# A change to a kernel

A Trainium2 kernel in raw Bass. Each change is traced through the code before it is run; then its result is given, and at the end why.

## The inputs

From the reference program:

~~~python
kernel_name = 'mk_flamingo_gated_d1_seqx_r8_ec2f2a'
~~~

The reference program's inputs, by name, type and shape:

~~~text
x: float32 [32, 56, 512]
ctx_4096: float32 [32, 1500, 512]
mask_SxS2_bk0: bool [56, 1500]
g_xattn: float32 [1]
g_ffn: float32 [1]
L0_xattn_w_q: float32 [512, 512]
L0_xattn_w_k: float32 [128, 512]
L0_xattn_w_v: float32 [128, 512]
L0_xattn_w_out: float32 [512, 512]
L0_ffn_gate_w: float32 [513, 3]
L0_ffn_gate_b: float32 [3]
L0_ffn_w1: float32 [3, 512, 512]
L0_ffn_b1: float32 [3, 512]
L0_ffn_w2: float32 [3, 512, 512]
L0_ffn_b2: float32 [3, 512]
~~~

## The kernel

This version passes the check below. Parts that the changes do not touch are left out, as marked.

~~~python
from contextlib import ExitStack
import concourse.bass as bass
from concourse import mybir
ALU = mybir.AluOpType
ACT = mybir.ActivationFunctionType
AX = mybir.AxisListType
F32 = mybir.dt.float32
BF16 = mybir.dt.bfloat16
I32 = mybir.dt.int32
U8 = mybir.dt.uint8
F16 = mybir.dt.float16
U32 = mybir.dt.uint32
P = 128
WIN = 32
S = P // WIN
LN_EPS = 1e-5
BIG = 1e30
LN_SCALE = 1024.0
TOP_SCALE = 2.0 ** 14
EXPONENT = 0x7F800000
# ... lines 21 to 30 stand in the diff
    + [("norms_down", 6, "prep")]
)
LEAD_PLAN = (
    [("norms_q", 2, "next"), ("xT0", 0, "next"), ("xT1", 1, "next"), ("Q0", 3, "next"), ("Q1", 6, "next")]
    + [("ctxT", 6, "next"), ("K", 7, "next"), ("V", 4, "next")]
)
BANK = {item: bank for item, bank, _ in PLAN + LEAD_PLAN}
def flamingo_block(nc, x, ctx_rows, mask, g_attn, g_ffn, wq, wk, wv, wo, gate_w, gate_r, gate_b, w1, b1, w2, b2, out):
    TOK, DM = x.shape
    NBATCH, KEYS, _ = ctx_rows.shape
    NQ = TOK // NBATCH
    U = 2 * NQ
    DUOS = TOK // (2 * U)
    NB = NBATCH // DUOS
    KC = DM // P
    NG, DH, HG = 8, 16, 4
    J = NG // S
    HP = HG // 2
    OC = S * DH + S
    NE = 3
# ... lines 51 to 56 left out
    def in_turn(turn, bank, before=None):
        n = 0
        for item, b, kind in (LEAD_PLAN if turn == "lead" else PLAN):
# ... lines 60 to 63 left out
    class Turn:
        def __init__(self, kind, D):
            self.kind, self.D = kind, D
            self.this, self.next, self.prev = (present(k, kind) for k in ("this", "next", "prev"))
        def before(self, item, bank=None):
            bank = BANK[item] if item else bank
            at = in_turn(self.kind, bank, item) if item else 0
            if self.kind == "lead":
                return at
            at += in_turn("lead", bank)
            if self.kind == "first":
                return at
            at += in_turn("first", bank)
            if self.kind == "mid":
                return (self.D - 1) * in_turn("mid", bank) + at
            at += (DUOS - 2) * in_turn("mid", bank)
            if self.kind == "last":
                return at
            return at + in_turn("last", bank)
    def over_turns(eng, body):
        body(Turn("lead", -1))
        body(Turn("first", 0))
        with eng.Fori(1, DUOS - 1) as D:
            body(Turn("mid", D))
        body(Turn("last", DUOS - 1))
        body(Turn("tail", DUOS))
    WINDOWS = KEYS // WIN
    OVERLAP = (WINDOWS + 1) * WIN - KEYS
    assert 0 < OVERLAP < WIN
    x_v = x.rearrange("(n u p) d -> n p u d", u=2, p=U)
    out_v = out.rearrange("(n u p) d -> n p u d", u=2, p=U)
    ctx_v = ctx_rows.rearrange("(n b) k d -> n b k d", b=NB)
    with ExitStack() as stack:
# ... lines 97 to 100 left out
        bank = [stack.enter_context(nc.psum_tensor(f"bank{i}", [P, 512], F32)) for i in range(8)]
        WQ, W1, W2 = 0, KC, KC + NE * KC
        CHUNKS = KC + 2 * NE * KC
        w_slots = sb("w_slots", [P, CHUNKS + 2, DM])
        wk_sb = sb("wk_sb", [P, KC, P])
        wv_sb = sb("wv_sb", [P, KC, P])
        wo_sb = sb("wo_sb", [P, HG, DM])
        w_split = w_slots[:].bitcast(F16).rearrange("p c (s n) -> p c s n", s=2)
        b1_sb = sb("b1_sb", [P, NE, KC])
# ... lines 110 to 113 left out
        N_Q, N_W1, N_ACT, N_W2, NORMS = 0, 2, 2 + NE, 2 + 2 * NE, 2 + 3 * NE
        sq = sb("sq", [P, NORMS])
        sq_all = sb("sq_all", [P, NORMS])
        root = sb("root", [P, NORMS])
        scale = sb("scale", [P, NORMS])
        unscale = sb("unscale", [P, NORMS])
        un_q = sb("un_q", [P, 2])
        un_up = sb("un_up", [P, NE + 1])
# ... lines 122 to 127 left out
        ident = sb("ident", [P, P])
        pair_ident = sb("pair_ident", [NQ, U], BF16)
# ... lines 130 to 140 left out
        ends = sb("ends", [NQ, 3])
        row_any = sb("row_any", [NQ, 1])
        row_any_bf = sb("row_any_bf", [NQ, 1], BF16)
        alive = sb("alive", [U, 1])
        verdict = sb("verdict", [1, 8])
        verdict_i = sb("verdict_i", [1, 2], I32)
        bias_win = sb("bias_win", [NQ, WIN], BF16)
        ctx_sb = sb("ctx_sb", [P, DM])
# ... lines 149 to 151 left out
        x_sb = sb("x_sb", [U, 2, DM])
        ln1_st = sb("ln1_st", [U, 2, 6])
        ln1_mv = sb("ln1_mv", [U, 2, 2])
        ln1_r = sb("ln1_r", [U, 3, 2])
        xn = sb("xn", [U, 2, DM])
        xnT = sb("xnT", [P, 2, 2, KC, U], F16)
        QT = sb("QT", [P, NB, HG, NQ])
        top = sb("top", [U, NB, HP * J * S])
        probs = sb("probs", [U, NB, HP * J * S, WIN])
        PT = sb("PT", [P, NB, HP * J, U])
# ... lines 162 to 164 left out
        OT = sb("OT", [P, 2, HG, 2, NQ])
# ... lines 166 to 203 left out
        wo_loaded = sem("wo_loaded")
        w1_loaded = sem("w1_loaded")
        norms_summed = sem("norms_summed")
        norm_step = sem("norm_step")
        norms_ready = sem("norms_ready")
        roots_ready = sem("roots_ready")
        scales_ready = sem("scales_ready")
        w_hi = sem("w_hi")
        w_lo = sem("w_lo")
# ... lines 213 to 217 left out
        w2_loaded = sem("w2_loaded")
# ... lines 219 to 221 left out
        mask_step = sem("mask_step")
        ends_ready = sem("ends_ready")
        ends_turned = sem("ends_turned")
        verdict_ready = sem("verdict_ready")
        row_any_ready = sem("row_any_ready")
        alive_turned = sem("alive_turned")
        alive_ready = sem("alive_ready")
        bias_ready = sem("bias_ready")
        gains_ready = sem("gains_ready")
        ctx_loaded = sem("ctx_loaded")
        ctx_read = sem("ctx_read")
        x_loaded = sem("x_loaded")
# ... lines 234 to 237 left out
        ln1_rstd = sem("ln1_rstd")
        xn_ready = sem("xn_ready")
# ... lines 240 to 264 left out
        g_dve = sem("g_dve")
# ... lines 266 to 268 left out
        def full(eng, turn, item):
            eng.wait_ge(bank_full[BANK[item]], turn.before(item) + 1)
            return bank_free[BANK[item]]
        def taken(eng, turn, item):
            eng.wait_ge(bank_free[BANK[item]], turn.before(item) + 1)
        G_PE = 3 + 3 * NB
        G_ACT = 1 + 2 * NB
        G_DVE = 3 + 6 * NB
        def carried(eng):
            eng.sem_inc(waits_carried, 1)
        def general(eng, flag, D, body):
            with eng.If(flag > 0):
                with eng.Fori(0, WINDOWS) as c:
                    body(D * (WINDOWS + 1) + c, c * WIN, False)
                body(D * (WINDOWS + 1) + WINDOWS, LAST, True)
        @block.sync
        def _(sp):
            sp.dma_start(mask_sb[:], mask).then_inc(mask_loaded, 16)
            sp.dma_start(x_sb[:], x_v[0]).then_inc(x_loaded, 16)
# ... lines 288 to 319 stand in the diff
                        for b in range(NB):
                            sp.dma_start(g_ctx[WIN * b:WIN * (b + 1), :],
                                         ctx_v[D, b, bass.ds(first_key, WIN), :]).then_inc(g_loaded, 16)
                    general(sp, flag, D, window)
                if turn.prev:
                    sp.wait_ge(y_ready, 2 * D)
# ... lines 326 to 332 stand in the diff
            steps = [0]
            g = nc.gpsimd
            def norm_one(N):
                pool.wait_ge(ln1_mean, 2 * N + 2)
                g.tensor_tensor(ln1_r[:, 0, :], ln1_mv[:, :, 1], eps_col[:], ALU.add).then_inc(ln1_step, 1)
                pool.wait_ge(ln1_step, 2 * N + 1)
                g.tensor_tensor(ln1_r[:, 1, :], ln1_r[:, 0, :], minus_half[0:U, 0:2], ALU.pow).then_inc(ln1_step, 1)
                pool.wait_ge(ln1_step, 2 * N + 2)
                g.tensor_tensor(ln1_r[:, 2, :], ln1_r[:, 1, :], alive[:].broadcast_to([U, 2]), ALU.mult).then_inc(ln1_rstd, 1)
            def roots(n, a, b):
                pool.wait_ge(norms_ready, n + 1)
                g.tensor_tensor(root[:, a:b], sq_all[:, a:b], minus_half[:, a:b], ALU.pow).then_inc(roots_ready, 1)
# ... lines 345 to 384 left out
            def body(turn):
                D = turn.D
                def finish(u):
                    taken(pool, turn, f"dn{NE * u + NE - 1}")
                    g.tensor_tensor(y[:, u, :], y[:, u, :], b2_sum[:, u, :], ALU.add).then_inc(y_ready, 1)
                if turn.next and turn.kind != "lead":
                    norm_one(D + 1)
                if turn.kind == "first":
                    roots(1, N_W1, N_W2)
                if turn.this:
                    for u in range(2):
                        pool.wait_ge(sums_inverted, 2 * D + u + 1)
                        for b in (2 * u, 2 * u + 1):
                            last = g.tensor_tensor(On[:, b],
                                                   O_sb[:, b, :, 0:S * DH].rearrange("p t (s d) -> p t s d", s=S),
                                                   O_rec[:, b].unsqueeze(3).broadcast_to([U, HP * J, S, DH]), ALU.mult)
                        last.then_inc(on_ready, 1)
                if turn.prev:
                    pool.wait_ge(coef_ready, D)
                    for u in range(2):
                        for e in range(NE):
                            n = 10 * (D - 1) + 5 * u + 2 * e
                            g.tensor_tensor((b2_part if e else b2_sum)[:, u, :], b2_sb[:, e, :],
                                            coef[:, u, e:e + 1].broadcast_to([U, DM]), ALU.mult).then_inc(b2_step, 1)
                            if e == 0:
                                pool.wait_ge(b2_step, n + 1)
                            else:
                                pool.wait_ge(b2_step, n)
                                g.tensor_tensor(b2_sum[:, u, :], b2_sum[:, u, :], b2_part[:, u, :], ALU.add).then_inc(b2_step, 1)
                                pool.wait_ge(b2_step, n + 1)
                    finish(0)
                if turn.this:
                    for u in range(2):
                        pool.wait_ge(ln2_mean, 2 * D + u + 1)
                        g.tensor_tensor(ln2_r[:, u, 0:1], ln2_mv[:, u, 1:2], eps_col[:, 0:1], ALU.add).then_inc(ln2_step, 1)
                        pool.wait_ge(ln2_step, 2 * D + u + 1)
                        g.tensor_tensor(ln2_r[:, u, 1:2], ln2_r[:, u, 0:1], minus_half[0:U, 0:1], ALU.pow).then_inc(ln2_rstd, 1)
                if turn.prev:
                    finish(1)
                if turn.kind == "first":
                    roots(2, N_W2, NORMS)
            over_turns(pool, body)
        @block.scalar
        def _(sca):
# ... lines 429 to 435 left out
            def square_sum(col, src):
                n = src.free_size()
                if squared[0]:
                    sca.wait_ge(norms_summed, squared[0])
                a.activation(squares[:, 0:n], src, ACT.Square, accum_out=sq[:, col:col + 1]).then_inc(norms_summed, 1)
                squared[0] += 1
            def slots(c0, n):
                return w_slots[:, c0 + 2:c0 + 2 + n, :].rearrange("p c n -> p (c n)")
            def round_weights(c0, c1, col, n):
                sca.wait_ge(scales_ready, n)
                for c in range(c0, c1):
                    if c >= 2:
                        sca.wait_ge(w_lo, c - 1)
                    a.activation(w_split[:, c, 0, :], w_slots[:, c + 2, :], ACT.Copy,
                                 scale=scale[:, col(c):col(c) + 1]).then_inc(w_hi, 1)
# ... lines 451 to 458 left out
            def body(turn):
# ... lines 460 to 463 left out
                def up(i, func, bias, unscale):
# ... lines 465 to 467 left out
                    for m in range(2):
                        k = 2 * (i % 2) + m
                        ins = a.activation(act_t[:, i % 2, m, :], bank[BANK[f"up{i}"]][:, m * 2 * U:(m + 1) * 2 * U], func,
                                           bias=bias[:, k:k + 1], scale=unscale)
                    return ins
                def round_act(i, src):
                    e, half = divmod(i, 2)
                    a.activation(act[:, 0, e, 2 * half:2 * half + 2, :].rearrange("p m t -> p (m t)"),
                                 src[:, i % 2].rearrange("p m t -> p (m t)"), ACT.Copy,
                                 scale=scale[:, N_ACT + e:N_ACT + e + 1]).then_inc(act_hi, 1)
                def turned_x():
                    for u in range(2):
                        full(sca, turn, f"xT{u}")
                        a.activation(xnT[:, 0, u].rearrange("p k t -> p (k t)"), bank[BANK[f"xT{u}"]][:, 0:KC * U],
                                     ACT.Copy, scale=LN_SCALE).then_inc(xT_hi, 1)
                def queries():
                    for u in range(2):
                        free = full(sca, turn, f"Q{u}")
                        a.activation(QT[:, 2 * u:2 * u + 2].rearrange("p b c q -> p c b q"),
                                     bank[BANK[f"Q{u}"]][:, 0:HG * U].rearrange("p (c b q) -> p c b q", c=HG, b=2),
# ... lines 488 to 493 stand in the diff
                if turn.next:
                    free = full(sca, turn, "ctxT")
                    a.activation(ctxT_sb[:].rearrange("p k n -> p (k n)"), bank[BANK["ctxT"]][:], ACT.Copy).then_inc(free, 1)
                if turn.prev:
                    for u in range(2):
                        full(sca, turn, f"hT{u}")
                        a.activation(hT[:, 0, :, u, :], bank[BANK[f"hT{u}"]][:, 0:KC * U].rearrange("p (k t) -> p k t", k=KC),
                                     ACT.Copy, scale=LN_SCALE).then_inc(hT_hi, 1)
# ... lines 502 to 513 left out
                if turn.prev:
                    sca.wait_ge(logits_ready, D)
                    a.activation(sc[:], sc[:], ACT.Exp).then_inc(gate_exp, 1)
                if turn.this:
                    def window(n, first_key, last):
                        sca.wait_ge(g_pe, n * G_PE + 2)
                        a.activation(g_ctxT[:].rearrange("p k n -> p (k n)"), bank[0][:], ACT.Copy).then_inc(g_act, 1)
                        for b in range(NB):
                            sca.wait_ge(g_dve, n * G_DVE + 3 + 6 * b + 5)
# ... lines 523 to 539 stand in the diff
                    for i in (4, 5):
                        up(i, ACT.Tanh, b1_half, un_up[:, NE:NE + 1]).then_inc(silu_tanh, 1)
                    for i in (4, 5):
                        sca.wait_ge(acted, 2 * (D - 1) + i - 3)
# ... lines 544 to 551 stand in the diff
                        for b in range(2):
                            last = a.activation(OT[:, u, :, b, :],
                                                bank[BANK[f"OT{u}"]][:, b * HG * NQ:(b + 1) * HG * NQ].rearrange("p (c q) -> p c q", c=HG),
                                                ACT.Copy)
                        last.then_inc(free, 1)
                if turn.kind == "first":
                    sca.wait_ge(w2_loaded, 16)
                    for e in range(NE):
                        square_sum(N_W2 + e, slots(W2 + e * KC, KC))
                if turn.this:
                    for u in range(2):
                        sca.wait_ge(h_ready, 2 * D + u + 1)
# ... lines 564 to 569 left out
        def _(dve):
            v = nc.vector
            dve.sem_inc(g_dve, 1)
            steps = [0]
            def step(ins):
                steps[0] += 1
                ins.then_inc(mask_step, 1)
                dve.wait_ge(mask_step, steps[0])
            def norm_stats(u, src, st, mv, stats, mean, n):
                v.bn_stats(st[:, u, :], src[:, u, :]).then_inc(stats, 1)
# ... lines 580 to 585 stand in the diff
            v.tensor_scalar(ends[:, 2:3], row_any[:], -1.0, None, ALU.mult)
            dve.wait_ge(x_loaded, 16)
            for u in range(2):
                norm_stats(u, x_sb, ln1_st, ln1_mv, ln1_stats, ln1_mean, u + 1)
            dve.wait_ge(alive_turned, 1)
            v.tensor_copy(alive[:], bank[1][0:U, 0:1]).then_inc(alive_ready, 1)
            dve.wait_ge(setup_pool, 3)
# ... lines 593 to 601 stand in the diff
            step(v.tensor_scalar(verdict[:, 4:5], verdict[:, 3:4], float(LAST), None, ALU.min))
            step(v.tensor_tensor(verdict[:, 5:6], verdict[:, 0:1], verdict[:, 1:2], ALU.add))
            step(v.tensor_scalar(verdict[:, 5:6], verdict[:, 5:6], float(-KEYS - WIN), None, ALU.add))
            step(v.tensor_scalar(verdict[:, 6:7], verdict[:, 2:3], 1.0, None, ALU.add))
            step(v.tensor_tensor(verdict[:, 5:6], verdict[:, 5:6], verdict[:, 6:7], ALU.max))
            step(v.tensor_scalar(verdict[:, 5:6], verdict[:, 5:6], 0.0, None, ALU.is_gt))
            v.tensor_copy(verdict_i[:, 0:1], verdict[:, 4:5])
            v.tensor_copy(verdict_i[:, 1:2], verdict[:, 5:6]).then_inc(verdict_ready, 1)
            dve.wait_ge(verdict_ready, 1)
            start = dve.value_load(verdict_i[0:1, 0:1], min_val=0, max_val=LAST)
            flag = dve.value_load(verdict_i[0:1, 1:2], min_val=0, max_val=1)
            def take_bias(dst, first_key):
                return v.tensor_scalar(dst[:], mask_sb[:, bass.ds(first_key, WIN)], row_any[:, 0:1], BIG,
# ... lines 615 to 635 stand in the diff
                                       group_sel[:].unsqueeze(1).unsqueeze(3).broadcast_to([P, NB, NG, WIN]), ALU.mult)
            def spread_values(dst, src):
                src = src[:, 0:P].rearrange("p (j s d) -> p j s d", j=J, s=S)
                for b in range(NB):
                    for s in range(S):
                        last = v.tensor_copy(dst[WIN * s:WIN * (s + 1), b, :, DH * s:DH * (s + 1)],
                                             src[WIN * b:WIN * (b + 1), :, s, :])
                return last
            def body(turn):
                D = turn.D
                def scores(b):
                    src = bank[b][0:U, :].rearrange("p (t k) -> p t k", k=WIN)
                    free = full(dve, turn, f"S{b}")
# ... lines 649 to 652 left out
                def take_probs(b):
                    free = full(dve, turn, f"PT{b}")
                    v.tensor_copy(PT[:, b].rearrange("p t q -> p (t q)"), bank[b][:, 0:HP * J * U]).then_inc(free, 1)
                def take_output(b):
                    free = full(dve, turn, f"O{b}")
                    v.tensor_copy(O_sb[:, b].rearrange("p t c -> p (t c)"), bank[b][0:U, 0:HP * J * OC]).then_inc(free, 1)
                def down(i):
                    u, e = divmod(i, NE)
                    free = full(dve, turn, f"dn{i}")
                    if e:
                        taken(dve, turn, f"dn{i - 1}")
# ... lines 664 to 675 stand in the diff
                def next_values():
                    free = full(dve, turn, "V")
                    spread_values(VB, bank[BANK["V"]]).then_inc(free, 1)
                def turned_x():
                    for u in range(2):
                        free = full(dve, turn, f"xT{u}")
                        dve.wait_ge(xT_hi, 2 * (D + 1) + u + 1)
                        v.scalar_tensor_tensor(xnT[:, 1, u].rearrange("p k t -> p (k t)"), bank[BANK[f"xT{u}"]][:, 0:KC * U],
                                               LN_SCALE, xnT[:, 0, u].rearrange("p k t -> p (k t)"),
                                               ALU.mult, ALU.subtract).then_inc(free, 1)
                def split_act(i, src):
                    e, half = divmod(i, 2)
                    hi, lo = (act[:, s, e, 2 * half:2 * half + 2, :].rearrange("p m t -> p (m t)") for s in range(2))
                    dve.wait_ge(act_hi, 6 * (D - 1) + i + 1)
# ... lines 690 to 708 stand in the diff
                gate_steps = [0]
                def gstep(ins):
                    gate_steps[0] += 1
                    ins.then_inc(gate_step, 1)
                    dve.wait_ge(gate_step, GATE_STEPS * (D - 1) + gate_steps[0])
                if turn.this:
                    scores(0)
                    scores(1)
                if turn.prev:
                    for u in range(2):
                        free = full(dve, turn, f"hT{u}")
# ... lines 720 to 726 left out
                if turn.prev:
                    free = full(dve, turn, "gate")
                    src = bank[BANK["gate"]]
# ... lines 730 to 734 left out
                    v.scalar_tensor_tensor(sc[:], src[0:U, 0:2 * NE].rearrange("p (u e) -> p u e", u=2), un_q[0:U, 1:2],
                                           sc[:], ALU.mult, ALU.add).then_inc(free, 1)
                    taken(dve, turn, "gate")
                    gstep(v.tensor_tensor(sc[:], sc[:], gb_sb[:].unsqueeze(1).broadcast_to([U, 2, NE]), ALU.add))
                    gstep(v.tensor_reduce(gt[:, 3, :], sc[:], AX.X, ALU.max))
                    v.tensor_tensor(sc[:], sc[:], gt[:, 3, :].unsqueeze(2).broadcast_to([U, 2, NE]),
                                    ALU.subtract).then_inc(logits_ready, 1)
                if turn.next and turn.kind != "lead":
                    N = D + 1
                    next_keys()
# ... lines 745 to 750 stand in the diff
                    take_output(0)
                    take_output(1)
# ... lines 753 to 759 stand in the diff
                if turn.this:
                    take_output(2)
                    take_output(3)
                    taken(dve, turn, "O2")
                    taken(dve, turn, "O3")
                    carried(dve)
                    def window(n, first_key, last):
                        k = [0]
                        def gdo(ins, wait=True):
                            k[0] += 1
                            ins.then_inc(g_dve, 1)
# ... lines 771 to 782 left out
                        for b in range(NB):
                            src = bank[3][0:U, :].rearrange("p (t k) -> p t k", k=WIN)
# ... lines 785 to 806 left out
                    with dve.If(flag > 0):
# ... lines 808 to 811 left out
                        with dve.Fori(0, WINDOWS) as c:
                            window(D * (WINDOWS + 1) + c, c * WIN, False)
                        window(D * (WINDOWS + 1) + WINDOWS, LAST, True)
                    for u in range(2):
                        v.reciprocal(O_rec[:, 2 * u:2 * u + 2].rearrange("p b t s -> p (b t) s"),
                                     O_sb[:, 2 * u:2 * u + 2, :, S * DH:].rearrange("p b t s -> p (b t) s")).then_inc(sums_inverted, 1)
# ... lines 818 to 837 stand in the diff
                    gstep(v.reciprocal(gt[:, 5, :], gt[:, 4, :]))
                    gstep(v.tensor_tensor(sc[:], sc[:], gt[:, 5, :].unsqueeze(2).broadcast_to([U, 2, NE]), ALU.mult))
                    v.tensor_tensor(gt[:, 6, :], sc[:, :, 0], sc[:, :, 1], ALU.is_ge)
# ... lines 841 to 901 left out
                if turn.kind == "first":
                    free = full(dve, turn, "norms_down")
# ... lines 904 to 906 left out
                    dve.sem_inc(norms_ready, 1)
                    scales(2, N_W2, NORMS)
                    v.tensor_tensor(un_down[:], unscale[:, N_W2:NORMS], unscale[:, N_ACT:N_W2], ALU.mult).then_inc(scales_ready, 1)
# ... lines 910 to 912 left out
            over_turns(dve, body)
        @block.tensor
        def _(pe):
            t = nc.tensor
            pe.sem_inc(g_pe, 1)
            pe.wait_ge(setup_pool, 2)
            pe.wait_ge(row_any_ready, 1)
            t.matmul(bank[1][0:U, 0:1], pair_ident[:], row_any_bf[:], start=True, stop=True).then_inc(alive_turned, 1)
            pe.wait_ge(setup_pool, 4)
            def find_window():
                pe.wait_ge(ends_ready, 1)
                for e in range(3):
                    last = t.transpose(bank[0][0:1, e * NQ:(e + 1) * NQ], ends[:, e:e + 1], ident[0:NQ, 0:NQ])
                last.then_inc(ends_turned, 1)
            def transposes(dst, src, rows):
                for k in range(KC):
                    last = t.transpose(dst[:, k * rows:(k + 1) * rows], src[:, k * P:(k + 1) * P], ident[0:rows, 0:rows])
                return last
            def chain(dst, pairs):
                for i, (left, right) in enumerate(pairs):
                    last = t.matmul(dst, left, right, start=i == 0, stop=i == len(pairs) - 1)
                return last
            def split_chain(dst, pairs):
                for i, (left, right) in enumerate(pairs):
                    t.matmul(dst, left(0), right(0), start=i == 0, stop=False)
                    t.matmul(dst, left(0), right(1), start=False, stop=False)
                    last = t.matmul(dst, left(1), right(0), start=False, stop=i == len(pairs) - 1)
                return last
            def score_item(dst, bias, keys, b):
# ... lines 942 to 944 left out
                for hp in range(HP):
                    for j in range(J):
                        c = (hp * J + j) * P
                        last = t.matmul(dst[0:U, c:c + P], QT[:, b, 2 * hp:2 * hp + 2, :].rearrange("p c q -> p (c q)"),
                                        keys[:, b, S * j:S * (j + 1), :], start=False, stop=True, skip_group_check=True)
                return last
            def probs_item(dst, b):
                for i in range(HP * J):
                    last = t.transpose(dst[:, i * U:(i + 1) * U],
# ... lines 954 to 967 left out
            def body(turn):
# ... lines 969 to 1005 left out
                def do_queries():
                    for u in range(2):
                        dst = item(f"Q{u}")
                        taken(pe, turn, f"xT{u}")
                        for c in range(HG):
                            last = split_chain(dst[:, c * U:(c + 1) * U],
# ... lines 1012 to 1014 left out
                def do_norms(name, a, b):
                    dst = item(name)
                    pe.wait_ge(norms_summed, b)
                    done(name, t.matmul(dst[:, 0:b - a], ones[:], sq[:, a:b], start=True, stop=True))
# ... lines 1019 to 1023 left out
                def turn_context():
                    dst = item("ctxT")
                    pe.wait_ge(ctx_loaded, 16 * NB * (D + 2))
                    done("ctxT", transposes(dst, ctx_sb, P))
                def do_keys():
                    dst = item("K")
                    taken(pe, turn, "ctxT")
                    done("K", key_item(dst, ctxT_sb, ctx_read))
                def do_values():
                    dst = item("V")
# ... lines 1034 to 1041 stand in the diff
                    pe.wait_ge(verdict_ready, 1)
                    flags.append(pe.value_load(verdict_i[0:1, 1:2], min_val=0, max_val=1))
                    pe.wait_ge(wkv_loaded, 32)
                    turn_context()
# ... lines 1046 to 1052 left out
                if turn.this:
                    for name in ("Q0", "K", "V") + (() if turn.next else ("Q1",)):
                        pe.wait_ge(bank_free[BANK[name]], turn.before(None, BANK[name]))
# ... lines 1056 to 1060 left out
                        pe.wait_ge(h_ready, 2 * (D - 1) + u + 1)
                        done(f"hT{u}", transposes(dst, h[:, u, :], U))
                if turn.this:
                    do_scores(2)
# ... lines 1065 to 1070 stand in the diff
                    taken(pe, turn, "hT1")
                    pe.wait_ge(h_summed, 2 * D)
                    for u in range(2):
                        split_chain(dst[0:U, u * NE:(u + 1) * NE], [(lambda s, k=k: hT[:, s, k, u, :],
# ... lines 1075 to 1094 left out
                if turn.this:
                    do_output(2)
                    do_output(3)
                    def window(n, first_key, last):
# ... lines 1099 to 1104 left out
                        pe.wait_ge(g_dve, n * G_DVE + 3)
                        for b in range(NB):
# ... lines 1107 to 1109 left out
                            pe.wait_ge(g_dve, n * G_DVE + 4 + 6 * b + 5)
                            output_item(bank[1], g_VB, b).then_inc(g_pe, 1)
                    with pe.If(flags[0] > 0):
                        for b in range(NB):
                            taken(pe, turn, f"O{b}")
                        carried(pe)
                        with pe.Fori(0, WINDOWS) as c:
                            window(D * (WINDOWS + 1) + c, c * WIN, False)
                        window(D * (WINDOWS + 1) + WINDOWS, LAST, True)
# ... lines 1119 to 1126 stand in the diff
                if turn.next:
                    do_queries()
                if turn.prev:
# ... lines 1130 to 1135 left out
                if turn.this:
                    for u in range(2):
                        dst = item(f"OT{u}")
                        pe.wait_ge(on_ready, 2 * D + u + 1)
                        for b in range(2):
                            for hp in range(HP):
                                c = (b * HP + hp) * U
                                last = t.transpose(dst[:, c:c + U],
# ... lines 1144 to 1163 left out
def kernel(**inputs):
# ... lines 1165 to 1170 left out
    B, NQ, DM = x.shape
    NG, HG, DH = 8, 4, 16
    KC = DM // P
# ... lines 1174 to 1200 left out
~~~

## The check

Each version is built for the chip and then run in the instruction-level simulator with its race detector on. The run must end, and the outputs must be finite and agree with the reference within bounds. A version can fail by a data race, a semaphore race, a deadlock, NaN or inf, wrong values, a read of memory that it has not written, or a refusal by the build. The simulator fills memory that was never written with NaN and refuses most reads of bytes that still belong to an earlier tile.

## Change 1, to the kernel above

~~~diff
--- before.py
+++ after.py
@@ -21,10 +21,10 @@
 TINY = 1e-30
 PLAN = (
     [("ctxT", 6, "next"), ("S0", 0, "this"), ("S1", 1, "this"), ("hT0", 4, "prev"), ("hT1", 5, "prev")]
-    + [("S2", 2, "this"), ("S3", 3, "this"), ("K", 7, "next"), ("gate", 6, "prev"), ("up0", 4, "prev"), ("up1", 5, "prev")]
+    + [("S2", 2, "this"), ("S3", 3, "this"), ("K", 7, "next"), ("norms_up", 4, "prep"), ("gate", 6, "prev"), ("up0", 4, "prev"), ("up1", 5, "prev")]
     + [("PT0", 0, "this"), ("PT1", 1, "this"), ("up2", 7, "prev"), ("O0", 0, "this"), ("O1", 1, "this")]
     + [("PT2", 2, "this"), ("PT3", 3, "this"), ("up3", 6, "prev"), ("O2", 2, "this"), ("O3", 3, "this")]
-    + [("xT0", 0, "next"), ("xT1", 1, "next"), ("V", 4, "next"), ("norms_up", 6, "prep")]
+    + [("xT0", 0, "next"), ("xT1", 1, "next"), ("V", 4, "next")]
     + [("up4", 5, "prev"), ("up5", 7, "prev"), ("Q0", 3, "next"), ("Q1", 6, "next"), ("rank", 2, "prev")]
     + [("dn0", 4, "prev"), ("dn1", 2, "prev"), ("dn2", 5, "prev"), ("OT0", 0, "this"), ("OT1", 1, "this")]
     + [("dn3", 7, "prev"), ("dn4", 4, "prev"), ("W0", 2, "this"), ("W1", 3, "this"), ("dn5", 5, "prev")]
@@ -288,32 +288,31 @@
             sp.dma_start(w_slots[:, WQ + 2:W1 + 2, :], wq).then_inc(wq_loaded, 16)
             sp.dma_start(wk_sb[:], wk).then_inc(wkv_loaded, 16)
             sp.dma_start(wv_sb[:], wv).then_inc(wkv_loaded, 16)
+            sp.dma_start(w_slots[:, W1 + 2:W2 + 2, :], w1).then_inc(w1_loaded, 16)
             sp.wait_ge(verdict_ready, 1)
             start = sp.value_load(verdict_i[0:1, 0:1], min_val=0, max_val=LAST)
             flag = sp.value_load(verdict_i[0:1, 1:2], min_val=0, max_val=1)
-            def body(turn):
+            def load_context(N):
+                for b in range(NB):
+                    sp.dma_start(ctx_sb[WIN * b:WIN * (b + 1), :], ctx_v[N, b, bass.ds(start, WIN), :]).then_inc(ctx_loaded, 16)
+            def body(turn, ahead=True):
                 D = turn.D
-                if turn.next:
-                    N = D + 1
-                    if turn.kind != "lead":
-                        sp.wait_ge(ctx_read, N)
-                        carried(sp)
-                        sp.wait_ge(xn_ready, 2 * N)
-                        carried(sp)
-                    for b in range(NB):
-                        sp.dma_start(ctx_sb[WIN * b:WIN * (b + 1), :],
-                                     ctx_v[N, b, bass.ds(start, WIN), :]).then_inc(ctx_loaded, 16)
-                    if turn.kind != "lead":
-                        sp.dma_start(x_sb[:], x_v[N]).then_inc(x_loaded, 16)
-                if turn.kind == "lead":
-                    sp.dma_start(w_slots[:, W1 + 2:W2 + 2, :], w1).then_inc(w1_loaded, 16)
-                    sp.dma_start(wo_sb[:], wo).then_inc(wo_loaded, 16)
-                    sp.dma_start(w_slots[:, W2 + 2:CHUNKS + 2, :], w2).then_inc(w2_loaded, 16)
                 if turn.this:
                     if turn.kind != "first":
                         sp.wait_ge(ln2_stats, 2 * D)
                         carried(sp)
                     sp.dma_start(xr[:], x_v[D]).then_inc(xr_loaded, 16)
+                if turn.kind == "first":
+                    sp.dma_start(wo_sb[:], wo).then_inc(wo_loaded, 16)
+                    sp.dma_start(w_slots[:, W2 + 2:CHUNKS + 2, :], w2).then_inc(w2_loaded, 16)
+                if ahead:
+                    sp.wait_ge(ctx_read, D + 2)
+                    carried(sp)
+                    load_context(D + 2)
+                    sp.wait_ge(xn_ready, 2 * (D + 2))
+                    carried(sp)
+                    sp.dma_start(x_sb[:], x_v[D + 2]).then_inc(x_loaded, 16)
+                if turn.this:
                     def window(n, first_key, last):
                         sp.wait_ge(g_pe, n * G_PE + 1)
                         carried(sp)
@@ -326,7 +325,14 @@
                     carried(sp)
                     sp.dma_start(out_v[D - 1], y[:]).then_inc(y_stored, 16)
             sp.sem_inc(y_stored, 1)
-            over_turns(sp, body)
+            load_context(0)
+            body(Turn("lead", -1))
+            body(Turn("first", 0))
+            with sp.Fori(1, DUOS - 2) as D:
+                body(Turn("mid", D))
+            body(Turn("mid", DUOS - 2), ahead=False)
+            body(Turn("last", DUOS - 1), ahead=False)
+            body(Turn("tail", DUOS), ahead=False)
             sp.wait_ge(y_stored, 16 * DUOS + 1)
         @block.gpsimd
         def _(pool):
@@ -488,6 +494,10 @@
                                      ACT.Copy, scale=un_q[:, 0:1]).then_inc(free, 1)
                 if turn.kind == "lead":
                     turned_x()
+                    sca.wait_ge(w1_loaded, 16)
+                    for e in range(NE):
+                        square_sum(N_W1 + e, slots(W1 + e * KC, KC))
+                        square_sum(N_ACT + e, b1_sb[:, e, :])
                     queries()
                     sca.wait_ge(verdict_ready, 1)
                     flags.append(sca.value_load(verdict_i[0:1, 1:2], min_val=0, max_val=1))
@@ -523,17 +533,14 @@
                             a.activation(g_decay[:], g_decay[:], ACT.Exp).then_inc(g_act, 1)
                             a.activation(probs[:, b], probs[:, b], ACT.Exp).then_inc(g_act, 1)
                     general(sca, flags[0], D, window)
-                if turn.kind == "first":
-                    sca.wait_ge(w1_loaded, 16)
-                    for e in range(NE):
-                        square_sum(N_W1 + e, slots(W1 + e * KC, KC))
-                        square_sum(N_ACT + e, b1_sb[:, e, :])
                 if turn.prev:
                     for i in (2, 3):
                         up(i, ACT.Gelu, b1_sb[:, 1, :], un_up[:, 1:2]).then_inc(bank_free[BANK[f"up{i}"]], 1)
                     for i in (2, 3):
                         taken(sca, turn, f"up{i}")
                         round_act(i, act_t)
+                if turn.kind == "first":
+                    round_weights(W1, W2, lambda c: N_W1 + (c - W1) // KC, 2)
                 if turn.next and turn.kind != "lead":
                     turned_x()
                 if turn.prev:
@@ -544,8 +551,6 @@
                         round_act(i, silu_u)
                 if turn.next and turn.kind != "lead":
                     queries()
-                if turn.kind == "first":
-                    round_weights(W1, W1 + NE * KC, lambda c: N_W1 + (c - W1) // KC, 2)
                 if turn.this:
                     for u in range(2):
                         free = full(sca, turn, f"OT{u}")
@@ -580,6 +585,27 @@
                 dve.wait_ge(stats, n)
                 carried(dve)
                 v.bn_aggr(mv[:, u, :], st[:, u, :]).then_inc(mean, 1)
+            norm_steps = [0]
+            def nstep(ins):
+                norm_steps[0] += 1
+                ins.then_inc(norm_step, 1)
+                dve.wait_ge(norm_step, norm_steps[0])
+            def scales(n, a, b):
+                dve.wait_ge(roots_ready, n + 1)
+                nstep(v.tensor_scalar(scale[:, a:b].bitcast(U32), root[:, a:b].bitcast(U32), EXPONENT, None, ALU.bitwise_and))
+                nstep(v.tensor_scalar(scale[:, a:b], scale[:, a:b], TOP_SCALE, None, ALU.mult))
+                nstep(v.reciprocal(unscale[:, a:b], scale[:, a:b]))
+            def split_weights(c0, c1, col):
+                for c in range(c0, c1):
+                    dve.wait_ge(w_hi, c + 1)
+                    v.scalar_tensor_tensor(w_split[:, c, 1, :], w_slots[:, c + 2, :], scale[:, col(c):col(c) + 1],
+                                           w_split[:, c, 0, :], ALU.mult, ALU.subtract).then_inc(w_lo, 1)
+            def normalise(N):
+                dve.wait_ge(ln1_rstd, N + 1)
+                for u in range(2):
+                    v.tensor_scalar(xn[:, u, :], x_sb[:, u, :], ln1_mv[:, u, 0:1], ln1_r[:, 2, u:u + 1],
+                                    ALU.subtract, ALU.mult).then_inc(xn_ready, 1)
+            lead = Turn("lead", -1)
             dve.wait_ge(mask_loaded, 16)
             step(v.tensor_reduce(row_any[:], mask_sb[:], AX.X, ALU.max))
             v.tensor_copy(row_any_bf[:], row_any[:]).then_inc(row_any_ready, 1)
@@ -593,9 +619,17 @@
             step(v.scalar_tensor_tensor(seen_at, key_up, float(-KEYS - 1), mask_sb[:], ALU.add, ALU.mult))
             step(v.tensor_reduce(ends[:, 0:1], seen_at, AX.X, ALU.min))
             step(v.tensor_scalar(ends[:, 0:1], ends[:, 0:1], -1.0, None, ALU.mult))
+            free = full(dve, lead, "norms_q")
+            v.tensor_scalar(sq_all[:, N_Q:N_W1], bank[BANK["norms_q"]][:, 0:2], TINY, None, ALU.max).then_inc(free, 1)
+            taken(dve, lead, "norms_q")
+            dve.sem_inc(norms_ready, 1)
             step(v.tensor_tensor(seen_at, mask_sb[:], key_up, ALU.mult))
+            scales(0, N_Q, N_W1)
+            v.tensor_scalar(un_q[:, 0:1], unscale[:, N_Q:N_Q + 1], DH ** -0.5 / LN_SCALE, None, ALU.mult)
+            v.tensor_scalar(un_q[:, 1:2], unscale[:, N_Q + 1:N_Q + 2], 1.0 / LN_SCALE, None, ALU.mult).then_inc(scales_ready, 1)
             step(v.tensor_reduce(ends[:, 1:2], seen_at, AX.X, ALU.max))
             v.memset(verdict[:], 0.0).then_inc(ends_ready, 1)
+            normalise(0)
             dve.wait_ge(ends_turned, 1)
             step(v.tensor_reduce(verdict[:, 0:3], bank[0][0:1, 0:3 * NQ].rearrange("p (e q) -> p e q", e=3), AX.X, ALU.max))
             step(v.tensor_scalar(verdict[:, 3:4], verdict[:, 0:1], -1.0, float(KEYS), ALU.mult, ALU.add))
@@ -615,21 +649,6 @@
                                        ALU.subtract, ALU.mult)
             take_bias(bias_win, start).then_inc(bias_ready, 1)
             dve.wait_ge(gains_ready, 2)
-            norm_steps = [0]
-            def nstep(ins):
-                norm_steps[0] += 1
-                ins.then_inc(norm_step, 1)
-                dve.wait_ge(norm_step, norm_steps[0])
-            def scales(n, a, b):
-                dve.wait_ge(roots_ready, n + 1)
-                nstep(v.tensor_scalar(scale[:, a:b].bitcast(U32), root[:, a:b].bitcast(U32), EXPONENT, None, ALU.bitwise_and))
-                nstep(v.tensor_scalar(scale[:, a:b], scale[:, a:b], TOP_SCALE, None, ALU.mult))
-                nstep(v.reciprocal(unscale[:, a:b], scale[:, a:b]))
-            def split_weights(c0, c1, col):
-                for c in range(c0, c1):
-                    dve.wait_ge(w_hi, c + 1)
-                    v.scalar_tensor_tensor(w_split[:, c, 1, :], w_slots[:, c + 2, :], scale[:, col(c):col(c) + 1],
-                                           w_split[:, c, 0, :], ALU.mult, ALU.subtract).then_inc(w_lo, 1)
             def spread_keys(dst, src):
                 return v.tensor_tensor(dst[:], src[:, 0:P].rearrange("p (b k) -> p b k", b=NB).unsqueeze(2)
                                        .broadcast_to([P, NB, NG, WIN]),
@@ -664,12 +683,6 @@
                     v.scalar_tensor_tensor(y[:, u, :], bank[BANK[f"dn{i}"]][0:U, :], coef_down[:, u, e:e + 1],
                                            (y if e else x1)[:, u, :],
                                            ALU.mult, ALU.add).then_inc(free, 1)
-                def next_norm():
-                    N = D + 1
-                    dve.wait_ge(ln1_rstd, N + 1)
-                    for u in range(2):
-                        v.tensor_scalar(xn[:, u, :], x_sb[:, u, :], ln1_mv[:, u, 0:1], ln1_r[:, 2, u:u + 1],
-                                        ALU.subtract, ALU.mult).then_inc(xn_ready, 1)
                 def next_keys():
                     free = full(dve, turn, "K")
                     spread_keys(KB, bank[BANK["K"]]).then_inc(free, 1)
@@ -690,19 +703,11 @@
                     v.scalar_tensor_tensor(lo, src[:, i % 2].rearrange("p m t -> p (m t)"), scale[:, N_ACT + e:N_ACT + e + 1],
                                            hi, ALU.mult, ALU.subtract).then_inc(act_ready, 1)
                 if turn.kind == "lead":
-                    free = full(dve, turn, "norms_q")
-                    v.tensor_scalar(sq_all[:, N_Q:N_W1], bank[BANK["norms_q"]][:, 0:2], TINY, None, ALU.max).then_inc(free, 1)
-                    taken(dve, turn, "norms_q")
-                    dve.sem_inc(norms_ready, 1)
-                    next_norm()
-                    scales(0, N_Q, N_W1)
-                    v.tensor_scalar(un_q[:, 0:1], unscale[:, N_Q:N_Q + 1], DH ** -0.5 / LN_SCALE, None, ALU.mult)
-                    v.tensor_scalar(un_q[:, 1:2], unscale[:, N_Q + 1:N_Q + 2], 1.0 / LN_SCALE, None, ALU.mult).then_inc(scales_ready, 1)
+                    split_weights(WQ, W1, lambda c: N_Q)
+                    turned_x()
                     nstep(v.tensor_scalar(gw_split[:, 0, :], gw_sb[:], scale[:, N_Q + 1:N_Q + 2], None, ALU.mult))
                     v.scalar_tensor_tensor(gw_split[:, 1, :], gw_sb[:], scale[:, N_Q + 1:N_Q + 2], gw_split[:, 0, :],
                                            ALU.mult, ALU.subtract).then_inc(gate_weights, 1)
-                    split_weights(WQ, W1, lambda c: N_Q)
-                    turned_x()
                     dve.wait_ge(consts_ready, 1)
                     next_keys()
                     next_values()
@@ -745,6 +750,20 @@
                     dve.wait_ge(x_loaded, 16 * (N + 1))
                     for u in range(2):
                         norm_stats(u, x_sb, ln1_st, ln1_mv, ln1_stats, ln1_mean, 2 * N + u + 1)
+                if turn.kind == "first":
+                    free = full(dve, turn, "norms_up")
+                    src = bank[BANK["norms_up"]]
+                    v.tensor_scalar(sq_all[:, N_W1:N_ACT], src[:, 0:NE], TINY, None, ALU.max)
+                    nstep(v.tensor_scalar(sq_all[:, N_ACT:N_W2], src[:, 0:NE], 2.0 * DM, None, ALU.mult))
+                    v.scalar_tensor_tensor(sq_all[:, N_ACT:N_W2], src[:, NE:2 * NE], 2.0, sq_all[:, N_ACT:N_W2],
+                                           ALU.mult, ALU.add).then_inc(free, 1)
+                    taken(dve, turn, "norms_up")
+                    nstep(v.tensor_scalar(sq_all[:, N_ACT:N_W2], sq_all[:, N_ACT:N_W2], TINY, None, ALU.max))
+                    v.tensor_scalar(sq_all[:, N_ACT:N_ACT + 1], sq_all[:, N_ACT:N_ACT + 1], 1.0, None, ALU.min).then_inc(norms_ready, 1)
+                    scales(1, N_W1, N_W2)
+                    v.tensor_scalar(un_up[:, 0:NE], unscale[:, N_W1:N_ACT], 1.0 / LN_SCALE, None, ALU.mult)
+                    v.tensor_scalar(un_up[:, NE:NE + 1], unscale[:, N_ACT - 1:N_ACT], 0.5 / LN_SCALE, None,
+                                    ALU.mult).then_inc(scales_ready, 1)
                 if turn.this:
                     take_probs(0)
                     take_probs(1)
@@ -753,7 +772,7 @@
                     take_probs(2)
                     take_probs(3)
                 if turn.next and turn.kind != "lead":
-                    next_norm()
+                    normalise(D + 1)
                 if turn.prev:
                     split_act(0, act_t)
                     split_act(1, act_t)
@@ -818,20 +837,6 @@
                 if turn.next and turn.kind != "lead":
                     turned_x()
                     next_values()
-                if turn.kind == "first":
-                    free = full(dve, turn, "norms_up")
-                    src = bank[BANK["norms_up"]]
-                    v.tensor_scalar(sq_all[:, N_W1:N_ACT], src[:, 0:NE], TINY, None, ALU.max)
-                    nstep(v.tensor_scalar(sq_all[:, N_ACT:N_W2], src[:, 0:NE], 2.0 * DM, None, ALU.mult))
-                    v.scalar_tensor_tensor(sq_all[:, N_ACT:N_W2], src[:, NE:2 * NE], 2.0, sq_all[:, N_ACT:N_W2],
-                                           ALU.mult, ALU.add).then_inc(free, 1)
-                    taken(dve, turn, "norms_up")
-                    nstep(v.tensor_scalar(sq_all[:, N_ACT:N_W2], sq_all[:, N_ACT:N_W2], TINY, None, ALU.max))
-                    v.tensor_scalar(sq_all[:, N_ACT:N_ACT + 1], sq_all[:, N_ACT:N_ACT + 1], 1.0, None, ALU.min).then_inc(norms_ready, 1)
-                    scales(1, N_W1, N_W2)
-                    v.tensor_scalar(un_up[:, 0:NE], unscale[:, N_W1:N_ACT], 1.0 / LN_SCALE, None, ALU.mult)
-                    v.tensor_scalar(un_up[:, NE:NE + 1], unscale[:, N_ACT - 1:N_ACT], 0.5 / LN_SCALE, None,
-                                    ALU.mult).then_inc(scales_ready, 1)
                 if turn.prev:
                     dve.wait_ge(gate_exp, D)
                     gstep(v.tensor_reduce(gt[:, 4, :], sc[:], AX.X, ALU.add))
@@ -1034,8 +1039,8 @@
                     taken(pe, turn, "ctxT")
                     done("V", value_item(dst, ctxT_sb))
                 if turn.kind == "lead":
+                    do_norms("norms_q", N_Q, N_W1)
                     find_window()
-                    do_norms("norms_q", N_Q, N_W1)
                     turn_x()
                     pe.wait_ge(w_lo, W1)
                     do_queries()
@@ -1065,6 +1070,8 @@
                     do_scores(3)
                 if turn.next:
                     do_keys()
+                if turn.kind == "first":
+                    do_norms("norms_up", N_W1, N_W2)
                 if turn.prev:
                     dst = item("gate")
                     taken(pe, turn, "hT0")
@@ -1119,8 +1126,6 @@
                 if turn.next:
                     turn_x()
                     do_values()
-                if turn.kind == "first":
-                    do_norms("norms_up", N_W1, N_W2)
                 if turn.prev:
                     do_up(4)
                     do_up(5)
~~~

### Trace

1. Hunks in order.
- PLAN: `norms_up` leaves bank 6 (after `V`) for bank 4, between `K` and `gate`.
- SP: `w1` is loaded before the verdict; context and `x_sb` loads run one turn earlier (`D + 2`); `wo` and `w2` move to turn first; the last turns are unrolled with `ahead=False`.
- ACT: the W1 and b1 square sums move to lead, before `queries()`; `round_weights(W1, W2, ..., 2)` moves ahead of `turned_x()` and `queries()` in first.
- DVE: helpers are defined earlier; norms_q, `scales(0)` and `normalise(0)` move into setup; `split_weights(WQ, W1)` and `turned_x()` precede the gate weights; the norms_up block moves from after `next_values()` to before `take_probs(0)`.
- PE: norms_q goes before `find_window()`; norms_up goes after `do_keys()`.

2. SP context loads. Does `ctx_sb` get overwritten early? `load_context(0)` feeds lead. Lead (D=-1) waits `ctx_read` 1 and loads context 1; first waits 2 and loads 2; mid D=1 waits 3 and loads 3. The loop stops at D=DUOS-3, which loads DUOS-1; nothing is loaded afterward. PE in turn D waits `ctx_loaded` 16*NB*(D+2), which is contexts 0..D+1. The next load is issued only after that context is read, so it cannot fill that count. Closed by `sp.wait_ge(ctx_read, D + 2)`.

3. SP x loads. `x_sb` receives x[D+2] after `xn_ready` 2*(D+2), so after `normalise(D+1)`. In lead that is 2, from `normalise(0)` in DVE setup; in first it is 4. `norm_stats` of block D+1 precedes its normalise on DVE. In turn D, DVE waits `x_loaded` 16*(D+2); that block was issued in SP turn D-1. The new SP wait stands before the general window, but DVE's `normalise(D + 1)` also stands before DVE's window, so there is no cycle there.

4. Early w1. It writes slots KC+2 up to W2+2. The WQ split writes chunks 0..KC-1 and reads slots 2..KC+1. These are disjoint. ACT waits `w1_loaded` 16 before squaring. `w2` starts at slot W2+2, above w1's range.

5. Setup on DVE. norms_q needs the PE matmul of the two q sums, now issued before `find_window()`, and `full(dve, lead, "norms_q")` waits for it. PE first needs `row_any_ready` and `setup_pool`; `row_any_ready` is posted earlier by DVE. `ends_ready` follows `scales(0)`, whose root comes from Pool. `normalise(0)` waits `ln1_rstd` 1, whose inputs `ln1_mean` 2 and `alive` are produced earlier in DVE's stream. Pool's order between its first root and `norm_one(0)` is in left-out lines, but both inputs exist before DVE blocks on the second. Nothing shown closes a loop.

6. Square sums. The count is 2 for q, then 2*NE=6 more, giving 8 = N_W2. `do_norms("norms_up", N_W1, N_W2)` waits 8. Each `square_sum` waits the previous count, so the increments are serial.

7. Bank 4. In lead it carries V; in first, `hT0` and `up0` are absent, so `norms_up` then `V`. PE issues norms_up after `do_keys()` and V later; DVE frees norms_up before `next_values()`. The order matches PLAN. Bank 6 in first keeps ctxT, then Q1, then `norms_down`.

8. DVE norms_up in first. `scales(1, ...)` waits `roots_ready` 2. Pool runs `norm_one(1)`, needing `ln1_mean` 4 from the `norm_stats` just above, then `roots(1, N_W1, N_W2)`, needing `norms_ready` 2 posted just before `scales`. `scales_ready` 2 is therefore reached.

9. ACT in first, by hand. After the window it runs `round_weights(W1, W2, ...)`. KC = DM/P; the copy of the whole 512-column bank into `ctxT_sb` as KC by P makes KC=4. So W1=4, W2=16 with NE=3. Inside, `if c >= 2: sca.wait_ge(w_lo, c - 1)`:
- c=4 waits `w_lo` 3; lead's `split_weights(WQ, W1)` left it at 4. Passes.
- c=5 waits 4. Passes.
- c=6 waits 5. This needs DVE to have split chunk 4, the first of W1.

Is that split ahead of anything waiting on ACT?

10. DVE in first, by hand. After norms_up come take_probs, take_output, `normalise(1)`, the outputs, the window, reciprocals, then
`turned_x()`, with `dve.wait_ge(xT_hi, 2 * (D + 1) + u + 1)`. For D=0, u=0 that is `xT_hi` 3. Lead's ACT `turned_x()` posted 2. The third comes from ACT's `turned_x()` in first, which now stands after `round_weights`.

11. Where is DVE's split of W1? Its call is in left-out lines, and the diff moves only the helper's definition. Its place can be bounded. Could it stand before DVE's `turned_x()`? In the passing version it reads `scale` columns that `scales(1, N_W1, N_W2)` wrote, and that block stood after `turned_x()` and `next_values()`. It also waits `w_hi` c+1, which ACT then posted only after `queries()`; those queries need PE's Q, which takes `xT` banks freed by DVE's `turned_x()`. A split ahead of `turned_x()` would have hung that version. Neither is there an added call in the changed lines: the moved norms_up block ends with `scales_ready`, with no split following. So the split still comes after `turned_x()`.

12. The cycle: ACT at c=6 waits `w_lo` 5; DVE gives it only after `turned_x()`; DVE sits on `xT_hi` 3; ACT gives it only after `round_weights`. Each queue issues its waits in program order, and the Trainium skill describes each engine as having its own instruction stream synchronised by semaphores, so neither can step past its wait. No other printed line increments `w_lo` or `xT_hi`. The flag does not matter: the general windows precede both points.

13. Could a failure arrive sooner? The places in steps 2 to 8 close on shown waits, and the moved PE work has its operands. The hang depends on no timing: in turn first, ACT stops with two of twelve W1 chunks rounded, DVE stops at its first `xT_hi` wait, and PE stalls on bank 0. The forecast is a deadlock.

Verdict before the run: it deadlocks (chance of passing: 4 in 100).

### Result

The version failed with a data race.

~~~text
PsumBankConflict: PSUM bank conflict (core 0): DVE READ(bank0) and the earlier PE WRITE(bank0) both use PSUM bank 0, partitions 0-31, and nothing orders them: the earlier instruction is PE instruction #9 and engine DVE is only synchronized with PE instructions through #5.
Prior Instruction I-3359 :  PE Matmult out=[dt.float32@bank0_set+336:[[512, 128], [1, 112]]] in=[dt.float32@ident_set:[[128, 112], [1, 112]], dt.float32@xn_set+384:[[1024, 112], [1, 128]]] start_tensor_calc=True stop_tensor_calc=True is_transpose=True tile_size=(128, 128) tile_position=(0, 0)  update:S[bank_full0]++1
Current Instruction I-1292 : DVE TensorReduce wait:S[ends_turned]>=1 out=[dt.float32@verdict_set:[[8, 1], [1, 3]]] in=[dt.float32@bank0_set:[[512, 1], [56, 3], [1, 56]]] op=AluOpType.max axis=AxisListType.X  update:S[mask_step]++1
~~~

## Trying a fix

The message has DVE's `ends_turned` wait and TensorReduce reading `bank0`, columns 0 to 167, while PE instruction #9 transposes `xn` into `bank0` at column 336; DVE is ordered only through PE #5, the last of three `ends` transposes. `find_window()` precedes `turn_x()` on PE, but the change put `normalise(0)` ahead of that reduce, so `xn_ready` no longer proves the read finished. A repair can restore that order: putting `normalise(0)` just after the reduce's `step` does so without a new semaphore. Separately, the cycle of steps 9 to 12 remains: ACT's chunk 6 waits `w_lo` 5, DVE waits `xT_hi` 3. The W1 split call is left out, very likely after DVE's `turned_x()`, so `round_weights` has to return behind `queries()`.

~~~diff
--- before.py
+++ after.py
@@ -540,6 +540,4 @@
                         taken(sca, turn, f"up{i}")
                         round_act(i, act_t)
-                if turn.kind == "first":
-                    round_weights(W1, W2, lambda c: N_W1 + (c - W1) // KC, 2)
                 if turn.next and turn.kind != "lead":
                     turned_x()
@@ -552,4 +550,6 @@
                 if turn.next and turn.kind != "lead":
                     queries()
+                if turn.kind == "first":
+                    round_weights(W1, W2, lambda c: N_W1 + (c - W1) // KC, 2)
                 if turn.this:
                     for u in range(2):
@@ -630,7 +630,7 @@
             step(v.tensor_reduce(ends[:, 1:2], seen_at, AX.X, ALU.max))
             v.memset(verdict[:], 0.0).then_inc(ends_ready, 1)
-            normalise(0)
             dve.wait_ge(ends_turned, 1)
             step(v.tensor_reduce(verdict[:, 0:3], bank[0][0:1, 0:3 * NQ].rearrange("p (e q) -> p e q", e=3), AX.X, ALU.max))
+            normalise(0)
             step(v.tensor_scalar(verdict[:, 3:4], verdict[:, 0:1], -1.0, float(KEYS), ALU.mult, ALU.add))
             step(v.tensor_scalar(verdict[:, 4:5], verdict[:, 3:4], float(LAST), None, ALU.min))
~~~

The reduce's `step` completes before `xn_ready` can rise, so PE cannot write `bank0` under it; PE posts `ends_turned` without needing `xn`. ACT now posts `xT_hi` 3 and 4 before waiting for W1 splits, so DVE can reach them. No semaphore count or space changes. The remaining risk is a fault in the moved loads, `norms_up` on bank 4 or the unrolled turns, which the first stop hid; the printed waits there close. Chance of passing: 80 in 100.

The patched version passed the check.

The run confirms the patched order, though not on a chip. The patch cures the race; the hang never ran alone, so its cure is unproven and rests on the place that step 11 infers for the left-out W1 split. "has to return behind `queries()`" is too strong: the printed cycle needs `round_weights` only behind ACT's `turned_x()`. Given up are `normalise(0)` ahead of the `ends_turned` wait and the early W1 rounding.

## Why change 1 failed

The PSUM page of the Trainium skill gives the deciding rule: a TensorE write and a VectorE read on one bank and quadrant at the same time raise `PSUM_COLLISION`, whatever the columns. Before the change, `next_norm()` in lead ran after the reduce's `step` wait, so `xn_ready` also guarded the bank. PE's wait on `xn_ready` in `turn_x()` stands in left-out lines; the pass of the patched version, with the race detector on, bears it out. On a chip, the x transposes for k=0 and k=1 (columns 0 to 223) could also overwrite the 168 ends columns before the reduce reads them, giving a wrong start or flag.

The likely second fault, not run, has its own rule: a queue cannot pass its own wait, so ACT must post what DVE needs before the split ahead of ACT's wait for that split.

The trace in hindsight. Step 5 went wrong. It followed `normalise(0)` only for liveness, and "Nothing shown closes a loop" does not say what `xn_ready` used to protect. Step 7 checked banks 4 and 6, not bank 0, and step 13 then claimed that steps 2 to 8 "close on shown waits". The printed `find_window` lines, `("xT0", 0, "next")` and the removed `next_norm()` in lead showed the lost order.

The hang of steps 9 to 12 lies in turn first, later than this race in lead. It is likely real but was not run, since the race stopped the simulator. The trace's error was to rank the hang first.

To carry over. When a producer such as `normalise(0)` moves ahead of another access on its own engine, here a PSUM read, check whether its semaphore was also what kept another engine from reusing that bank or buffer. Scratch uses outside the bank plan, like the `ends` transposes, need this check too.
